# State-space scan layer fused with a top-two mixture of experts

A Trainium2 kernel in raw Bass, and a series of changes to it. Each change is traced through the code, then its result is given.

The kernel normalises the token rows, routes each token to two experts through one-hot matmuls, and then runs `STEPS` steps that interleave a state-space scan with expert matmuls. In a step ACT writes decays into `a_ps` and copies rows of C into `c_ps`, Pool forms `u`, DVE scans into `h` and weighs it into `hc`, and PE sums `hc` into `y_ps`. In the same step PE, ACT and Pool prepare one eighth of the next sequence, gather expert rows into the two buffers of `xg`, and scatter weighted expert outputs from the two buffers of `o_sb`. Every engine has its own instruction stream, and hand-counted semaphores order all of them, often started at 1 so that a first wait passes. All PSUM work uses one tensor, `bank`, whose eight banks are shared by views over time.

## The inputs

The reference program's inputs, by name, type and shape:

~~~text
L0_attn_x: float32 [16, 1024, 256]
L0_attn_log_A: float32 [256, 32]
L0_attn_B_w: float32 [32, 256]
L0_attn_B_b: float32 [32]
L0_attn_C_w: float32 [32, 256]
L0_attn_C_b: float32 [32]
L0_attn_D_skip: float32 [256]
L0_attn_dt_w: float32 [256, 256]
L0_attn_dt_b: float32 [256]
L0_ffn_wg: float32 [256, 8]
L0_ffn_w1: float32 [8, 256, 1024]
L0_ffn_b1: float32 [8, 1024]
L0_ffn_w2: float32 [8, 1024, 256]
L0_ffn_b2: float32 [8, 256]
~~~

## The kernel

This version passes the check below. Parts that the changes do not touch are left out, as marked.

~~~python
from contextlib import ExitStack
import concourse.bass as bass
from concourse import mybir
ALU = mybir.AluOpType
ACT = mybir.ActivationFunctionType
AX = mybir.AxisListType.X
F32 = mybir.dt.float32
BF16 = mybir.dt.bfloat16
I32 = mybir.dt.int32
P = 128
EPS = 1e-5
def ssm_moe(nc, x, log_a, bc_wt, bc_b, d_skip, dt_wt, dt_b, wg, w1, b1_t, w2, b2,
            ident_d, upper_d, emin_d, iota_d, tokval_d, rsum_d, out):
    B, S, D = x.shape
    T = B * S
    N = log_a.shape[1] // 2
    R = 4
    RD = P // R
    NJ = N // R
    NQ = D // RD
    E, _, H = w1.shape
    CAP = 2 * T // E
    NT = T // P
    KD = D // P
    HALF = S // 2
    TB = HALF // P
    NG = 8
    HPB = N // NG
    STEPS = B * 2 * HPB
    SPE = STEPS // E
    SPS = 2 * HPB
    JPS = 2
    GPP = NQ // 2
    G = 4
    U = 4
    NGRP = NT // G
    HC = H // P
    SL = 2 * T // STEPS
    SJ = SL // P
    Q = S // NG
    LPE = CAP // P
    ROT = 2
    BIG = float(1 << 20)
    xf = x.rearrange("b s d -> (b s) d")
    outf = out.rearrange("b s d -> (b s) d")
    xn_d = nc.dram_tensor("xn_rows", [T, D + 2], F32, kind="Internal").ap()
    bc_d = nc.dram_tensor("bc_rows", [4 * 2 * N, S], F32, kind="Internal").ap()
    dt_d = nc.dram_tensor("dt_rows", [2 * D, S], F32, kind="Internal").ap()
    b2_d = nc.dram_tensor("b2_rows", [3, E * D], BF16, kind="Internal").ap()
    dtx_d = nc.dram_tensor("dtx_rows", [2 * D, S], F32, kind="Internal").ap()
    def groups(a):
        return a.rearrange("(i j p) d -> i p j d", p=P, j=G)
    with ExitStack() as ctx:
        def sb(name, shape, dt=F32):
            return ctx.enter_context(nc.sbuf_tensor(name, shape, dt))
        def sem(name):
            return ctx.enter_context(nc.semaphore(name))
        bank = ctx.enter_context(nc.psum_tensor("bank", [P, 8, 512], F32))
# ... lines 59 to 80 left out
        b2_rest = sb("b2_rest", [P, E * D // P])
        b2_cut = sb("b2_cut", [P, 3, E * D // P], BF16)
        w1_sb = sb("w1_sb", [P, KD, H])
        w2_sb = sb("w2_sb", [P, HC, D])
        HR = NG
        h = sb("h", [P, HR, S])
        bstat = sb("bstat", [P, G, 6])
        mv = sb("mv", [P, 2, G, 2])
        rstd = sb("rstd", [P, 2, G])
        eps_c = sb("eps_c", [P, 1])
        b_sb = sb("b_sb", [P, 2, S])
        c_sb = sb("c_sb", [P, 2, S])
        dt = sb("dt", [P, GPP, S])
        dtx = sb("dtx", [P, GPP, S])
        xt_in = dt[:].rearrange("p a t -> p (a t)").rearrange("p (a j d) -> p a j d", a=U, d=D)
        xn = h[:, 0:GPP].rearrange("p a t -> p (a t)").rearrange("p (a j d) -> p a j d", a=U, d=D)
        logit, pos, oh0, oh1 = (dtx[:, i, :].rearrange("p (i e) -> p i e", e=E) for i in range(4))
        oh = [oh0, oh1]
        HB = 4
# ... lines 100 to 106 left out
        OHB = 8
        oh_c = hc[:, 4:8].bitcast(BF16).rearrange("p a t -> p (a t)").rearrange("p (s i c r) -> p s i c r", s=2, c=E * LPE, r=2)
        gates = sb("gates", [P, NT, 2])
        UB = 4
        u = sb("u", [P, UB, S])
        lt_sb = u[:, 0, 0:G * P]
        oh_p, oh_low, oh_high = (u[:, i, :].bitcast(BF16).rearrange("p (s i c r) -> p s i c r", s=2, c=P, r=2)
# ... lines 114 to 139 left out
        o_sb = sb("o_sb", [P, 2, SJ, D])
        y_ps = bank[:, 0:2, :]
        a_ps = [bank[:, 2 + 2 * i:4 + 2 * i, :].rearrange("p b c -> p (b c)") for i in range(2)]
        c_ps = bank[:, 6, :]
# ... lines 144 to 155 left out
        b2_out = sem("b2_out")
        b2_in = sem("b2_in")
        bc_filled = sem("bc_filled")
        x_in = [sem(f"x_in{i}") for i in range(U)]
        stats_done = sem("stats_done")
        aggr_done = sem("aggr_done")
        std_done = sem("std_done")
        rstd_done = sem("rstd_done")
        xn_done = sem("xn_done")
        xn_out = [sem(f"xn_out{i}") for i in range(U)]
        xr_in = [sem(f"xr_in{i}") for i in range(2)]
        xr_turned = sem("xr_turned")
        rows_done = sem("rows_done")
        wg_ready = sem("wg_ready")
        base_out = sem("base_out")
        sk_used = sem("sk_used")
        turned = sem("turned")
        xnt_done = sem("xnt_done")
        lt_copied = sem("lt_copied")
# ... lines 175 to 194 left out
        c_in = [sem(f"c_in{i}") for i in range(2)]
        dt_in = [sem(f"dt_in{i}") for i in range(4)]
        dtx_in = [sem(f"dtx_in{i}") for i in range(4)]
        dt_st = sem("dt_st")
        dtx_st = sem("dtx_st")
        b_st = sem("b_st")
        w1_in = sem("w1_in")
        w2_in = sem("w2_in")
        xg_in = sem("xg_in")
        xg_first = sem("xg_first")
        gidx_done = sem("gidx_done")
        sidx_done = sem("sidx_done")
        o_scattered = sem("o_scattered")
        fill_done = sem("fill_done")
        evac_done = sem("evac_done")
        xgt_filled = sem("xgt_filled")
        xgt_done = sem("xgt_done")
        c_ready = sem("c_ready")
        a_ready = sem("a_ready")
        u_ready = sem("u_ready")
        scan_done = sem("scan_done")
        hc_done = sem("hc_done")
        nsum_done = sem("nsum_done")
        gate_mul = sem("gate_mul")
        gate_ready = sem("gate_ready")
# ... lines 220 to 225 left out
        v_done = sem("v_done")
        za_done = sem("za_done")
        ze_done = sem("ze_done")
        l_done = sem("l_done")
        dt_done = sem("dt_done")
        prep_done = sem("prep_done")
        FD = HC // 2
        NPR = NG // 2
        FS = FD + SJ
        TURNED0, XNT0, SCAN0, NSUM0 = U, 2, UB, 2
        NBASE = B
        OHQ = 2 * NT // OHB // NG
        OHP = OHB // 2
        def settle(eng):
            eng.sem_inc(waits_passed, 1)
        def long_loop(eng, n=E):
            return nc.Fori(0, n, engines=bass.OrderedEngineSet([eng.engine]), hint_back_edge=True)
        def start_at_one(eng, *sems):
            for s in sems:
                eng.sem_inc(s, 1)
        block = ctx.enter_context(nc.Block())
        @block.sync
        def _(sp):
            start_at_one(sp, *xn_out, b_st, dt_st, dtx_st, xr_turned)
            x_g, xn_g = groups(xf), groups(xn_d[:, 0:D])
            def load_x(par, grp):
                sp.dma_start(xt_in[:, par], x_g[bass.ds(grp, 1)].rearrange("a p j d -> (a p) j d")).then_inc(x_in[par], 16)
# ... lines 253 to 263 left out
            def rows_out(pos, grp, r):
                sp.wait_ge(xn_done, pos + 2)
                sp.dma_start(xn_g[bass.ds(grp, 1)].rearrange("a p j d -> (a p) j d"),
                             xn[:, r]).then_inc(xn_out[r], 16)
            with long_loop(sp, NGRP // U - 2) as ii:
                for r in range(U):
                    rows_out(ii * U + r, ii * U + r + U, r)
# ... lines 271 to 281 left out
            def load_w1(e):
                src = w1[bass.ds(e, 1)].rearrange("a (k p) h -> p (a k) h", p=P)
                sp.dma_start(w1_sb[:], src).then_inc(w1_in, 16)
            def load_w2(e):
                src = w2[bass.ds(e, 1)].rearrange("a (c p) d -> p (a c) d", p=P)
                sp.dma_start(w2_sb[:], src).then_inc(w2_in, 16)
            def load_bc(dst, sem_in, row, jj):
                first = jj // (2 * NG) % 4 * 2 * N + row + jj % NG * R
                src = bc_d[bass.ds(first, R), :].unsqueeze(0).to_broadcast([RD, R, S])
                sp.dma_start(dst, src).then_inc(sem_in, 16)
            def load_b(buf, jj):
                load_bc(b_sb[:, buf, :], b_in[buf], N, jj)
            def load_c(buf, jj):
                load_bc(c_sb[:, buf, :], c_in[buf], 0, jj)
            def load_group(dst, src_d, sem_in, par, gh, gp):
                src = src_d[(par * NQ + gh * GPP + gp) * RD:(par * NQ + gh * GPP + gp + 1) * RD, :]
                sp.dma_start(dst[:, gp, :], src.unsqueeze(1).to_broadcast([RD, R, S])).then_inc(sem_in, 16)
            def load_dt(par, gh, gp):
                load_group(dt, dt_d, dt_in[gp], par, gh, gp)
            def load_dtx(par, gh, gp):
                load_group(dtx, dtx_d, dtx_in[gp], par, gh, gp)
            def store_bc(p, slot, q):
                sp.dma_start(bc_d[bass.ds(slot * 2 * N, 2 * N), bass.ds(q * Q, Q)], bcv[:]).then_inc(b_st, 16)
            def rows_of(t, par, q):
                return t[bass.ds(par * D, D), bass.ds(q * Q, Q)].rearrange("(k p) t -> p k t", p=P)
            def store_dt(p, par, q):
                sp.wait_ge(dt_done, p + 2)
                settle(sp)
                sp.dma_start(rows_of(dt_d, par, q), dt_n[:]).then_inc(dt_st, 16)
            def store_dtx(p, par, q):
                sp.wait_ge(prep_done, p + 2)
                settle(sp)
                sp.dma_start(rows_of(dtx_d, par, q), dtx_n[:]).then_inc(dtx_st, 16)
            def load_rows(buf, seq, q):
                sp.dma_start(xr[:, buf, :], xn_d[bass.ds(seq * S + q * Q, Q), 0:D]).then_inc(xr_in[buf], 16)
            rows = T // NBASE
            def base(i):
                sp.dma_start(outf[i * rows:(i + 1) * rows].rearrange("(p r) d -> p (r d)", p=P),
                             xf[i * rows:(i + 1) * rows].rearrange("(p r) d -> p (r d)", p=P)).then_inc(base_out, 16)
# ... lines 321 to 368 left out
                    def next_dtx(gp):
                        sp.wait_ge(u_ready, st * NPR + 2 + gp // 2 + 2)
                        settle(sp)
                        sp.wait_ge(dtx_st, 16 * NG * (b + gh + 1) + 1)
                        settle(sp)
                        load_dtx(npar, ngh, gp)
# ... lines 375 to 386 left out
                    def next_c(j):
                        sp.wait_ge(c_ready, 4 * st + (1 if j == 1 else 3) + 2)
                        settle(sp)
                        load_c(j, 2 * st + 2 - j)
# ... lines 391 to 428 left out
            for i in range(2):
                sp.wait_ge(b_in[i], 16 * (STEPS + 1))
                sp.wait_ge(c_in[i], 16 * (STEPS + 1))
            for gp in range(GPP):
                sp.wait_ge(dt_in[gp], 16 * (2 * B + 1))
                sp.wait_ge(dtx_in[gp], 16 * (2 * B + 1))
            sp.wait_ge(b_st, 16 * (NG + 2 + STEPS) + 1)
            sp.wait_ge(dt_st, 16 * (NG + 1 + STEPS) + 1)
            sp.wait_ge(dtx_st, 16 * (NG + 1 + STEPS) + 1)
            sp.wait_ge(xr_in[0], 16 * (STEPS // 2 + 1))
            sp.wait_ge(xr_in[1], 16 * (STEPS // 2))
        @block.tensor
        def _(pe):
            def turn(dst, src, start):
                return pe.matmul(dst, src, ident[:], start=start, stop=True, is_transpose=True, skip_group_check=True)
# ... lines 444 to 446 left out
            def turn_group(pos):
                pe.wait_ge(xn_done, pos + 2)
                pe.wait_ge(xnt_done, pos - 1 + XNT0)
                for k in range(KD):
                    for j in range(G):
                        mm = turn(bank[:, 2 * (pos % 2) + k, j * P:(j + 1) * P], xn[:, pos % U, j, k * P:(k + 1) * P], True)
                mm.then_inc(turned, 1)
            def logits(n):
                pe.wait_ge(xnt_done, U * (n + 1) + XNT0)
                pe.wait_ge(lt_copied, n)
                w = P // U
# ... lines 458 to 462 left out
            def turn_logits(n):
                pe.wait_ge(lt_copied, n + 1)
                pe.wait_ge(lg_copied, n)
                for j in range(G):
                    mm = turn(bank[:, 5, j * P:(j + 1) * P], lt_sb[:, j * P:(j + 1) * P], True)
                mm.then_inc(lt_turned, 1)
# ... lines 469 to 482 left out
            def prep_bc(par, q):
                for k in range(KD):
                    src = xnt[:, bass.ds(par, 1), k, bass.ds(q * Q, Q)].rearrange("p a t -> p (a t)")
                    mm = pe.matmul(bc_ps, bcw[:, k, :], src, start=(k == 0), stop=(k == KD - 1))
                return mm
            def prep(p, par, q):
                pe.wait_ge(bcv_done, p)
                prep_z(par, q).then_inc(prep_filled, 1)
                prep_bc(par, q).then_inc(bc_filled, 1)
# ... lines 492 to 498 left out
            def map_batch(n, o):
                pe.wait_ge(oh_ready, n + 1)
                pe.wait_ge(low_ready, n + 1)
                for r in range(OHB):
                    i, k = r // 2, r % 2
                    pe.matmul(map_low, oh_low[:, o % 2, i, :, k], oh_c[:, o % 2, i, :, k],
                              start=False, stop=True, skip_group_check=True)
                    mm = pe.matmul(map_high, oh_high[:, o % 2, i, :, k], oh_c[:, o % 2, i, :, k],
                                   start=False, stop=True, skip_group_check=True)
                mm.then_inc(oh_used, 1)
            pe.wait_ge(weights_in, 16 * 8)
# ... lines 510 to 514 left out
            pe.wait_ge(map_cleared, 1)
            with long_loop(pe, NG - 2) as q:
                prep(q + 2, 0, q + 2)
                for o in range(OHQ):
# ... lines 519 to 525 left out
            def turn_slots(dst, buf):
                for kk in range(KD):
                    for j in range(SJ):
                        mm = turn(dst[:, kk, j * P:(j + 1) * P], xg[:, buf, j, kk * P:(kk + 1) * P], True)
                mm.then_inc(xgt_filled, 1)
            def sum_states(th):
                for c in range(GPP):
                    mm = pe.matmul(y_ps[c * RD:(c + 1) * RD, th, :], rsum[:], hc[:, GPP * th + c, :],
                                   start=False, stop=True, skip_group_check=True, tile_position=(0, c * RD))
                mm.then_inc(nsum_done, 1)
            def turn_y(th):
                for tb in range(TB):
                    mm = turn(y_ps[:, th, tb * P:(tb + 1) * P],
                              y_t[:, th, :].rearrange("c (p j) -> c j p", j=TB)[:, tb, :], True)
                mm.then_inc(yt_turned, 1)
            def add_skip(par, gh, th):
                pe.matmul(y_ps[:, th, :], dskip_m[:, gh, :],
                          xnt[:, bass.ds(par, 1), gh, th * HALF:(th + 1) * HALF].rearrange("p a t -> p (a t)"),
                          start=True, stop=True, skip_group_check=True).then_inc(sk_used, 1)
            pe.wait_ge(xg_first, 16 * SJ)
            turn_slots(first_turn_ps, 0)
            with long_loop(pe) as e:
                for st_e in range(SPE):
                    b, s = e * (SPE // SPS) + st_e // SPS, st_e % SPS
                    st = b * SPS + s
                    gh, ng = s // HPB, s % HPB
                    hf = 2 * b + gh
                    ex = e + st_e // (SPE - ROT)
                    def free(f):
                        pe.wait_ge(evac_done, st * FS + f + 1)
                        settle(pe)
# ... lines 557 to 567 left out
                    def moe_down(j):
# ... lines 569 to 571 left out
                        for c in range(HC):
                            pe.matmul(m_ps[:, j, :], ht[:, c, j * P:(j + 1) * P], w2_sb[:, c, :],
                                      start=(c == 0), stop=False)
                        pe.matmul(m_ps[:, j, :], ones_h[:], b2_parts[:, bass.ds(ex * D, D)],
                                  start=False, stop=True).then_inc(fill_done, 1)
                    def quad(i):
                        pe.wait_ge(hc_done, st * 4 + i + 2)
                        sum_states(i % 2)
                    par, q = (b + 1 + (s + 2) // NG) % 2, (s + 2) % NG
                    def prepare_bc():
                        pe.wait_ge(rows_done, st)
                        pe.wait_ge(hc_done, st * 4 + 2)
                        settle(pe)
                        prep_bc(par, q).then_inc(bc_filled, 1)
                    def prepare_z():
                        pe.wait_ge(hc_done, st * 4 + 3)
                        settle(pe)
                        prep_z(par, q).then_inc(prep_filled, 1)
                    def turn_rows():
                        pe.wait_ge(xr_in[s % 2], 16 * (e * (SPE // 2) + st_e // 2 + 1))
# ... lines 592 to 596 left out
                    def y_turned(th):
                        pe.wait_ge(yt_ready, 2 * hf + th + 1)
                        turn_y(th)
                    def skip(th):
                        pe.wait_ge(y_evac, 2 * hf + th + 2)
                        settle(pe)
                        add_skip(b % 2, gh, th)
# ... lines 604 to 606 left out
                    quad(0)
                    moe_up(2)
                    if ng == 0:
                        y_turned(0)
                    prepare_z()
                    moe_up(3)
                    if ng == 0:
                        skip(0)
                    quad(1)
                    pe.wait_ge(xg_in, 16 * SJ * (st + 1))
                    pe.wait_ge(hc_done, st * 4 + 4)
                    turn_slots(turn_ps, (s + 1) % 2)
                    if ng == 0:
                        y_turned(1)
                    moe_down(0)
                    quad(2)
                    turn_rows()
                    if ng == 0:
                        skip(1)
                    moe_down(1)
                    quad(3)
            for th in range(2):
                pe.wait_ge(hc_done, STEPS * 4 + th + 2)
                sum_states(th)
                pe.wait_ge(yt_ready, 2 * 2 * B + th + 1)
                turn_y(th)
        @block.scalar
        def _(act):
            start_at_one(act, evac_done, a_ready, c_ready, y_evac, gate_ready, rows_done)
            act.sem_inc(xnt_done, XNT0)
            act.wait_ge(setup_dve, 1)
            act.wait_ge(aggr_done, 1)
            def std(par):
                return act.activation(rstd[:, par, :], mv[:, par, :, 1], ACT.Sqrt, bias=eps_c[:, 0:1])
            def turned_out(pos):
                act.wait_ge(turned, pos + 1 + TURNED0)
                act.wait_ge(logits_done, pos // U)
                act.activation(xnt_part[pos % U], bank[:, 2 * (pos % 2):2 * (pos % 2) + 2, :], ACT.Copy).then_inc(xnt_done, 1)
            def logits_copy(n):
                act.wait_ge(logits_done, n + 1)
                act.wait_ge(lt_turned, n)
                act.activation(lt_sb, bank[:, 4, :], ACT.Copy).then_inc(lt_copied, 1)
            def logits_out(n):
                act.wait_ge(lt_turned, n + 1)
                first = (n + 1) * U % NGRP * G
                act.activation(logit[:, first:first + U * G, :].rearrange("p (i j) e -> p i j e", j=G),
                               bank[:, 5, :].rearrange("p (j i c) -> p i j c", j=G, i=U)[:, :, :, 0:E],
                               ACT.Copy).then_inc(lg_copied, 1)
# ... lines 655 to 671 left out
            def evac_z(p, buf):
                act.wait_ge(dt_done, p)
                for g in range(KD):
                    ins = act.activation(zv[:, buf, g, :], z_ps[:, g * Q:(g + 1) * Q], ACT.Identity, bias=dtb[:, g:g + 1])
                return ins
            def evac_bc(p):
                act.wait_ge(b_st, 16 * p + 1)
                return act.activation(bcv[:], bc_ps, ACT.Identity, bias=bcb[:, 0:1])
            def evac_prep(p, buf):
                act.wait_ge(prep_filled, p + 1)
                act.wait_ge(bc_filled, p + 1)
                evac_z(p, buf).then_inc(v_done, 1)
                evac_bc(p).then_inc(bcv_done, 1)
            def softplus(p, buf):
                act.activation(za[:], zv[:, buf], ACT.Abs).then_inc(za_done, 1)
                act.wait_ge(za_done, p + 1)
                act.activation(ze[:], za[:], ACT.Exp, scale=-1.0).then_inc(ze_done, 1)
                act.activation(zv[:, buf], zv[:, buf], ACT.Relu)
            def log_part(p, buf):
                act.wait_ge(ze_done, p + 1)
                act.activation(zl[:, buf], ze[:], ACT.Ln, bias=1.0).then_inc(l_done, 1)
            def low_part(n, buf):
                act.wait_ge(ohp_done, n + 1)
                act.activation(oh_low[:, buf].rearrange("p i c r -> p (i c r)"),
                               oh_p[:, buf].rearrange("p i c r -> p (i c r)"), ACT.Copy,
                               scale=tokval[:, 0:1]).then_inc(low_ready, 1)
            def first_prep(p):
                evac_prep(p, p % 2)
                act.wait_ge(v_done, p + 1)
                softplus(p, p % 2)
                log_part(p, p % 2)
# ... lines 703 to 708 left out
            act.dma_start(xn_d[:, D:D + 2].rearrange("(i p) d -> p i d", p=P), gates[:]).then_inc(gates_out, 16)
            with long_loop(act, NG // 2) as qq:
                for i in range(2):
                    q = qq * 2 + i
                    for o in range(OHQ):
                        low_part(q * OHQ + o, o % 2)
# ... lines 715 to 721 left out
            def decay(k, col):
                act.activation(a_ps[k % 2], dt[:, k % GPP, :], ACT.Exp, scale=a_neg[:, col:col + 1]).then_inc(a_ready, 1)
            def slots_in(src, turned):
                act.wait_ge(xgt_filled, turned)
                act.activation(xgt[:], src, ACT.Copy).then_inc(xgt_done, 1)
                act.wait_ge(xgt_done, turned)
            def y_down(th, value):
                act.wait_ge(nsum_done, value)
                act.activation(y_t[:, th, :], y_ps[:, th, :], ACT.Copy).then_inc(yt_ready, 1)
            def y_up(th, gh, turned):
                act.wait_ge(yt_turned, turned)
                act.activation(y_sb[:, th * TB:(th + 1) * TB, gh * P:(gh + 1) * P],
                               y_ps[:, th, :].rearrange("p (j d) -> p j d", d=P), ACT.Copy).then_inc(y_evac, 1)
            act.wait_ge(gate_out, 2)
            act.wait_ge(zeroed, 3)
# ... lines 737 to 744 left out
            with long_loop(act) as e:
                for st_e in range(SPE):
# ... lines 747 to 752 left out
                    def filled(f):
                        act.wait_ge(fill_done, st * FS + f + 1)
                        settle(act)
# ... lines 756 to 762 left out
                    def bc_out():
                        act.wait_ge(bc_filled, p + 1)
                        evac_bc(p).then_inc(bcv_done, 1)
                        act.wait_ge(bcv_done, p + 1)
                    def z_out():
                        act.wait_ge(prep_filled, p + 1)
                        evac_z(p, s % 2).then_inc(v_done, 1)
                        act.wait_ge(v_done, p + 1)
                    def rows_turned():
                        rpar, rq = (b + 1 + (s + 3) // NG) % 2, (s + 3) % NG
                        act.wait_ge(xr_turned, st + 2)
                        settle(act)
                        act.activation(xnt[:, bass.ds(rpar, 1), :, rq * Q:(rq + 1) * Q].rearrange("p a k t -> p (a k) t"),
                                       row_ps, ACT.Copy).then_inc(rows_done, 1)
                    def down_out(j):
                        if j == 0:
                            act.wait_ge(gate_ready, st + 2)
                        filled(FD + j)
                        act.activation(o_sb[:, s % 2, j, :], m_ps[:, j, :], ACT.Copy,
                                       scale=gate[:, j:j + 1]).then_inc(evac_done, 1)
                    def c_copy(i):
                        if i == 0:
                            act.wait_ge(rows_done, st + 2)
                            act.wait_ge(c_in[1], 16 * (st + 2))
                            act.wait_ge(hc_done, 4 * st + 5)
                        else:
                            if i == 2:
                                act.wait_ge(c_in[0], 16 * (st + 1))
                            act.wait_ge(hc_done, 4 * st + i + 1)
                        j, th = (0 if i in (2, 3) else 1), i % 2
                        act.activation(c_ps, c_sb[:, j, th * HALF:(th + 1) * HALF], ACT.Copy).then_inc(c_ready, 1)
                    def gates_in():
                        for j in range(SJ):
                            ins = act.activation(gate2[:, j:j + 1], xg[:, s % 2, j, D + 1:D + 2], ACT.Copy,
                                                 scale=slot_k[:, bass.ds((st + ROT) * SJ + j, 1), 1])
                        ins.then_inc(gate_mul, 1)
                        act.wait_ge(gate_mul, st + 1)
                        settle(act)
                        for j in range(SJ):
                            ins = act.activation(gate[:, j:j + 1], xg[:, s % 2, j, D:D + 1], ACT.Identity,
                                                 scale=slot_k[:, bass.ds((st + ROT) * SJ + j, 1), 0], bias=gate2[:, j:j + 1])
                        ins.then_inc(gate_ready, 1)
                    def lay_gather():
                        act.wait_ge(xg_in, 16 * SJ * (st + 1))
                        settle(act)
                        act.activation(gidx[:], slot_tok[:, bass.ds((st + ROT + 2) * SJ + SJ, SJ)], ACT.Copy).then_inc(gidx_done, 1)
                    def lay_scatter():
                        act.wait_ge(o_scattered, 16 * SJ * (st + 1))
                        settle(act)
                        act.activation(sidx[:], slot_dst[:, bass.ds((st + ROT + 1) * SJ, SJ)], ACT.Copy).then_inc(sidx_done, 1)
                    for k in range(NG):
                        tk, ts = (k + 2) % NG, s + (k + 2) // NG
                        tng, tgh = ts % HPB, ts // HPB % 2
                        if k == 3:
                            z_out()
                            c_copy(2)
                        if tng == 0 and tk < GPP:
                            act.wait_ge(dt_in[tk], 16 * (2 * b + ts // HPB + 1))
                        if k == 7:
                            rows_turned()
                        act.wait_ge(scan_done, st * NG + k + 1 + SCAN0)
                        decay(tk, (JPS * tng + tk // GPP) * NQ + tgh * GPP + tk % GPP)
                        if k == 0:
# ... lines 826 to 829 left out
                        if k == 1:
                            up_out(1)
                            if ng == 0:
                                y_down(0, 4 * st + 1 + NSUM0)
                        if k == 2:
                            up_out(2)
# ... lines 836 to 840 left out
                        if k == 4:
                            up_out(3)
                            if ng == 0:
                                y_down(1, 4 * st + 2 + NSUM0)
                            slots_in(turn_ps, st + 2)
                            act.wait_ge(v_done, p + 1)
# ... lines 847 to 854 left out
                        if k == 7:
                            c_copy(0)
                            down_out(1)
                            lay_scatter()
            act.wait_ge(hc_done, 4 * STEPS + 2)
            act.activation(c_ps, c_sb[:, 1, HALF:S], ACT.Copy).then_inc(c_ready, 1)
            act.wait_ge(y_out, 16 * B)
            for th in range(2):
                y_down(th, 4 * STEPS + th + 1 + NSUM0)
                y_up(th, 1, 2 * 2 * B + th + 1)
        @block.gpsimd
        def _(pool):
# ... lines 867 to 886 left out
            def dt_sum(p, buf):
                pool.wait_ge(l_done, p + 1)
                pool.wait_ge(dt_st, 16 * p + 1)
                pool.wait_ge(prep_done, p + 1)
                settle(pool)
                pool.tensor_tensor(dt_n[:], zv[:, buf], zl[:, buf], ALU.add).then_inc(dt_done, 1)
            def dtx_part(p, par, q):
# ... lines 894 to 896 left out
                pool.tensor_tensor(dtx_n[:], dt_n[:],
                                   xnt[:, bass.ds(par, 1), :, bass.ds(q * Q, Q)].rearrange("p a k t -> p (a k) t"),
                                   ALU.mult).then_inc(prep_done, 1)
            with pool.Fori(0, NG) as q:
                dtx_part(q, 0, q)
            dtx_part(NG, 1, 0)
            def gather(nx, buf, j):
# ... lines 904 to 908 left out
                pool.indirect_dma_start(xg[:, buf, j, :], None, xn_d, rows,
                                        bounds_check=T - 1, oob_is_err=False).then_inc(xg_in, 16)
            def scatter(st, buf, j, added):
                if j == 0:
                    pool.wait_ge(sidx_done, st + 1)
                    pool.wait_ge(evac_done, st * FS + 1)
                    if added is not None:
                        pool.wait_ge(y_out, 16 * added)
                    settle(pool)
                rows = bass.IndirectOffsetOnAxis(ap=sidx[:, j:j + 1], axis=0)
                pool.indirect_dma_start(outf, rows, o_sb[:, buf, j, :], None, bounds_check=T - 1, oob_is_err=False,
                                        compute_op=ALU.add).then_inc(o_scattered, 16)
            out_y = outf.rearrange("(b h p j) d -> b p h (j d)", b=B, h=2, p=P)
            y_rows = y_sb[:].rearrange("p (h j) d -> p h (j d)", h=2)
            def add_y(seq, h0, h1):
                pool.dma_start(out_y[bass.ds(seq, 1), :, h0:h1].rearrange("a p h x -> (a p) h x"),
                               y_rows[:, h0:h1], accum_op=ALU.add).then_inc(y_out, 16)
            pool.wait_ge(gates_out, 16)
            pool.wait_ge(map_ready, 1)
            for j in range(SJ):
                rows = bass.IndirectOffsetOnAxis(ap=slot_tok[:, (ROT + 1) * SJ + j:(ROT + 1) * SJ + j + 1], axis=0)
                pool.indirect_dma_start(xg[:, 0, j, :], None, xn_d, rows,
                                        bounds_check=T - 1, oob_is_err=False).then_inc(xg_first, 16)
            pool.tensor_copy(gidx[:], slot_tok[:, (ROT + 2) * SJ:(ROT + 3) * SJ]).then_inc(gidx_done, 2)
            pool.tensor_copy(sidx[:], slot_dst[:, 0:SJ]).then_inc(sidx_done, 1)
            pool.wait_ge(base_out, 16 * NBASE)
            pool.wait_ge(zeroed, 2)
            with long_loop(pool) as e:
                for st_e in range(SPE):
                    b, s = e * (SPE // SPS) + st_e // SPS, st_e % SPS
                    st = b * SPS + s
                    gh, ng = s // HPB, s % HPB
                    hf = 2 * b + gh
                    adds = gh == 0 and ng == 1
                    for m in range(NPR):
                        j, gp = m // 2, 2 * (m % 2)
                        if gp == 0:
                            pool.wait_ge(b_in[j], 16 * (st + 1))
                        if ng == 0 and m < 2:
                            for g in (gp, gp + 1):
                                pool.wait_ge(dtx_in[g], 16 * (hf + 1))
                        pool.wait_ge(scan_done, st * NG + 2 * m + 1 - UB + 1 + SCAN0)
                        pool.tensor_tensor(u[:, gp:gp + 2, :], dtx[:, gp:gp + 2, :],
                                           b_sb[:, j, :].unsqueeze(1).to_broadcast([P, 2, S]), ALU.mult).then_inc(u_ready, 1)
                        if m == 0 and adds:
                            pool.wait_ge(y_evac, 2 * hf + 3)
                            pool.wait_ge(o_scattered, 16 * SJ * st)
                            settle(pool)
                            add_y((b + B - 1) % B, 0, 2)
                        if m == 0:
                            gather(st + 1, (s + 1) % 2, 0)
                        if m == (1 if adds else 0):
                            gather(st + 1, (s + 1) % 2, 1)
                        if m == 1:
                            dt_sum(NG + 1 + st, (s + 1) % 2)
                            dtx_part(NG + 1 + st, (b + 1 + (s + 1) // NG) % 2, (s + 1) % NG)
                        if m >= 2:
                            scatter(st, (s + 1) % 2, m - 2, b + 1 if adds else None)
            for j in range(SJ):
                scatter(STEPS, 1, j, None)
            pool.wait_ge(o_scattered, 16 * SJ * (STEPS + 1))
            for th in range(2):
                pool.wait_ge(y_evac, 2 * 2 * B + th + 2)
                add_y(B - 1, th, th + 1)
            pool.wait_ge(y_out, 16 * (B + 2))
            pool.wait_ge(xg_in, 16 * SJ * STEPS)
        @block.vector
        def _(dve):
            start_at_one(dve, xn_done, hc_done, dt_done)
            seq = [0]
            def link(ins):
                seq[0] += 1
                ins.then_inc(dve_seq, 1)
                dve.wait_ge(dve_seq, seq[0])
            dve.memset(eps_c[:], EPS)
# ... lines 984 to 987 left out
            def stats(par):
                for j in range(G):
                    ins = dve.bn_stats(bstat[:, j, :], xt_in[:, par, j, :])
                return ins
            def aggr(par):
                for j in range(G):
                    ins = dve.bn_aggr(mv[:, par, j, :], bstat[:, j, :])
                return ins
# ... lines 996 to 998 left out
            aggr(0).then_inc(aggr_done, 1)
            with long_loop(dve, NGRP // U) as ii:
                for r in range(U):
                    grp, s2 = ii * U + r, r % 2
# ... lines 1003 to 1013 left out
                    dve.wait_ge(xn_out[r], 16 * ii + 1)
                    dve.wait_ge(turned, grp - U + 1 + TURNED0)
                    for j in range(G):
                        ins = dve.tensor_scalar(xn[:, r, j, :], xt_in[:, r, j, :], mv[:, s2, j, 0:1],
# ... lines 1018 to 1028 left out
            for k in range(2):
# ... lines 1030 to 1034 left out
                if k == 0:
                    link(dve.scalar_tensor_tensor(out=logit, in0=oh[0], scalar=-3.0e38, in1=logit,
                                                  op0=ALU.mult, op1=ALU.add))
                dve.sem_inc(gate_in, 1)
            dve.tensor_tensor(e2, mx[1], mx[0], ALU.subtract).then_inc(gate_in, 1)
            def prep_dt(p, buf):
                dve.wait_ge(l_done, p + 1)
                dve.wait_ge(dt_st, 16 * p + 1)
                dve.wait_ge(prep_done, p + 1)
                dve.scalar_tensor_tensor(out=dt_n[:], in0=zv[:, buf], scalar=0.0, in1=zl[:, buf],
                                         op0=ALU.max, op1=ALU.add).then_inc(dt_done, 1)
            prep_dt(0, 0)
            tot = bank[:, 2:4, :].rearrange("p b c -> p (b c)").rearrange("p (i e) -> p i e", e=E)
            before = bank[:, 0:2, :].rearrange("p b c -> p (b c)").rearrange("p (i e) -> p i e", e=E)
            for k in range(2):
# ... lines 1050 to 1059 left out
                link(dve.tensor_reduce(loc[k], logit, AX, ALU.add))
                dve.sem_inc(gate_out, 1)
                link(dve.tensor_copy(tmp_i, loc[k]))
                link(dve.tensor_scalar(tmp_i2, tmp_i, LPE - 1, None, ALU.bitwise_and))
# ... lines 1064 to 1070 left out
                link(dve.tensor_tensor(col[:, k, :], col[:, k, :], idx[k], ALU.add))
            dve.sem_inc(dtx_free, 1)
            prep_dt(1, 1)
            dve.wait_ge(setup_act, 3)
            link(dve.tensor_scalar(mx[0], e2, 1.0, None, ALU.add))
# ... lines 1076 to 1082 left out
            link(dve.tensor_copy(col_h[:], col_f))
            dve.sem_inc(oh_used, 2)
            def wide(t, n):
                return t[:, 0:n, :].unsqueeze(1).to_broadcast([P, OHP, n, 2])
            def pairs(t, g, n):
                return t[:, bass.ds(g * OHB, OHB)].rearrange("p (i r) -> p i r", r=2).unsqueeze(2).to_broadcast([P, OHP, n, 2])
            def one_hots(q):
                for o in range(OHQ):
                    g, buf = q * OHQ + o, o % 2
                    dve.wait_ge(oh_used, g + 1)
                    settle(dve)
                    dve.tensor_tensor(oh_p[:, buf], wide(iota_pair, P), pairs(prt_h, g, P), ALU.is_equal).then_inc(ohp_done, 1)
                    dve.tensor_tensor(oh_c[:, buf], wide(iota_pair, E * LPE), pairs(col_h, g, E * LPE), ALU.is_equal)
                    dve.wait_ge(ohp_done, g + 1)
                    dve.tensor_tensor(oh_high[:, buf], oh_p[:, buf], pairs(num_h, g, P), ALU.mult).then_inc(oh_ready, 1)
            with long_loop(dve, NG // 2 - 1) as qq:
                for i in range(2):
                    one_hots(qq * 2 + i)
                    prep_dt(qq * 2 + i + 2, i)
            one_hots(NG - 2)
            prep_dt(NG, 0)
            one_hots(NG - 1)
            dve.wait_ge(oh_used, 2 * NT // OHB + 2)
            dst, tok = slot_dst[:, SJ:SJ + E * LPE], slot_tok[:, SJ:SJ + E * LPE]
            link(dve.tensor_scalar(map_f[:], map_high, float(P), -1.0, ALU.mult, ALU.add))
            link(dve.tensor_tensor(map_f[:], map_f[:], map_low, ALU.add))
            link(dve.tensor_copy(tok, map_f[:]))
            dve.tensor_scalar(tok, tok, T - 1, None, ALU.bitwise_and).then_inc(map_ready, 1)
            dve.wait_ge(map_ready, 1)
            dve.tensor_scalar(slot_k[:, 0:E * LPE, 0], map_f[:], float(T), None, ALU.is_lt)
            dve.tensor_scalar(slot_k[:, 0:E * LPE, 1], map_f[:], float(T), None, ALU.is_ge)
# ... lines 1114 to 1118 left out
            link(dve.tensor_copy(slot_dst[:, SJ + E * LPE:SJ + E * LPE + ROT * SJ], slot_dst[:, SJ:SJ + ROT * SJ]))
            link(dve.tensor_copy(slot_k[:, E * LPE:E * LPE + ROT * SJ, :], slot_k[:, 0:ROT * SJ, :]))
            def weigh(st, i):
                j, th = (0 if i in (2, 3) else 1), i % 2
                dve.wait_ge(c_ready, 4 * st + i + 2)
                dve.wait_ge(nsum_done, 4 * st + i - 1 + NSUM0)
                dve.wait_ge(scan_done, st * NG + (4 if j == 0 else 0) + SCAN0)
                dve.tensor_tensor(hc[:, GPP * th:GPP * (th + 1), :], h[:, GPP * j:GPP * (j + 1), th * HALF:(th + 1) * HALF],
                                  c_ps.unsqueeze(1).to_broadcast([P, GPP, HALF]), ALU.mult).then_inc(hc_done, 1)
            dve.memset(y_ps.rearrange("p b c -> p (b c)"), 0.0).then_inc(nsum_done, NSUM0)
            dve.wait_ge(zeroed, 3)
            dve.sem_inc(scan_done, SCAN0)
            with dve.Fori(0, STEPS) as st:
                for k in range(NG):
                    if k % 2 == 0:
                        dve.wait_ge(u_ready, st * NPR + k // 2 + 2)
                    dve.wait_ge(a_ready, st * NG + k + 2)
                    if k % GPP == 0:
                        dve.wait_ge(hc_done, 4 * st + (1 if k == 0 else 3))
                    dve.tensor_tensor_scan(h[:, k, :], a_ps[k % 2], u[:, k % UB, :], 0.0,
                                           ALU.mult, ALU.add).then_inc(scan_done, 1)
                    if k % 2 == 0:
                        weigh(st, k // 2)
            weigh(STEPS, 0)
            weigh(STEPS, 1)
def kernel(**inputs):
    import numpy as np
    import concourse.bacc as bacc
    from concourse.bass_utils import run_bass_kernel_spmd
    g = {n: np.asarray(a) for n, a in inputs.items()}
    x = g["L0_attn_x"]
    D = x.shape[2]
    N = g["L0_attn_log_A"].shape[1]
    E, H = g["L0_ffn_b1"].shape
    T = x.shape[0] * x.shape[1]
# ... lines 1154 to 1157 left out
    arrays = {
# ... lines 1159 to 1172 left out
        "emin_d": np.tile(np.arange(E, dtype=np.float32) - E, (P, 1)),
        "iota_d": np.tile(np.arange(E * lpe, dtype=np.float32), (P, 1)),
# ... lines 1175 to 1177 left out
    arrays = {n: np.ascontiguousarray(a) for n, a in arrays.items()}
    nc = bacc.Bacc("TRN2", target_bir_lowering=False, num_devices=1)
    args = [nc.dram_tensor(n, a.shape, mybir.dt.from_np(a.dtype), kind="ExternalInput").ap() for n, a in arrays.items()]
    out = nc.dram_tensor("out_rows", x.shape, F32, kind="ExternalOutput").ap()
# ... lines 1182 to 1185 left out
~~~

## The check

Each version is built for the chip and then run in the instruction-level simulator with its race detector on. The run must end, and the outputs must be finite and agree with the reference within bounds. A version can fail by a data race (a PSUM bank conflict among them), a semaphore race, a deadlock, NaN or inf, wrong values, a read of memory that it has not written, or a refusal by the build. The simulator fills memory that was never written with NaN and refuses most reads of bytes that still belong to an earlier tile.

## Change 1, to the kernel above

~~~diff
--- before.py
+++ after.py
@@ -782,7 +782,6 @@
                                        scale=gate[:, j:j + 1]).then_inc(evac_done, 1)
                     def c_copy(i):
                         if i == 0:
-                            act.wait_ge(rows_done, st + 2)
                             act.wait_ge(c_in[1], 16 * (st + 2))
                             act.wait_ge(hc_done, 4 * st + 5)
                         else:
~~~

The change removes the ACT engine's wait on `rows_done` at `st + 2` from the first branch of `c_copy`. Two things are to be checked: whether `prep_bc` still reads its block of `xnt` only after `rows_turned` has finished writing it, and whether the copy into `c_ps` still starts only once the read of `row_ps` just before it can no longer be disturbed.

`prepare_bc` in step `st` reads block `(s + 2) % NG`, which `rows_turned` wrote in step `st - 1`. That write lifts `rows_done`, which starts at 1, to `st + 1`, while PE waits for `st`. Its other wait, `hc_done` at `st * 4 + 2`, leads through `weigh(st, 0)` and `c_ready` to `c_copy(0)` of step `st - 1`. That copy no longer waits on `rows_done`, so the order rests on ACT's queue alone.

At `k == 7` ACT issues `rows_turned`, a `decay`, then `c_copy(0)`. `c_ps` is all of bank 6. The view `row_ps` stands in a line left out, but the removed wait, which held the write of `c_ps` back until `row_ps` had been read, implies that it shares that bank. The remaining waits reach back to older ACT work: `scan_done` for scan 7 needs the decay issued at k = 5, and `hc_done` at `4 * st + 5` is `weigh(st, 3)`, fed by a copy ahead of `rows_turned`.

Nothing orders the write of `c_ps` after the read of `row_ps`: a data race. On the chip a 1024-column decay separates the two, and neighbouring ACTIVATEs overlap by only about 93 ns (the Trainium skill, ScalarE: Activation LUTs), so the two should not meet there, but the detector asks for a semaphore.

Verdict: it fails with a data race.

Result: the version failed with a data race.

~~~text
RaceCondition: Single-core race (core 0)
WRITE(bank) without proper synchronization with prior op READ(bank) which is Activation instruction #228, but this WRITE is only synchronized with Activation instructions through #223.
Prior Instruction I-5730 : ACT Activation out=[dt.float32@xnt_set+2432:[[4096, 128], [1024, 2], [1, 128]]] in=[dt.float32@bank_set+3072:[[4096, 128], [1, 256]], 0, 1, 0] func=ActivationFunctionType.Copy  update:S[rows_done]++1
Current Instruction I-5741 : ACT Activation wait:S[hc_done]>=R[Activation_tmp_5738] out=[dt.float32@bank_set+3072:[[4096, 128], [1, 512]]] in=[dt.float32@c_sb_set+1024:[[2048, 128], [1, 512]], 0, 1, 0] func=ActivationFunctionType.Copy  update:S[c_ready]++1
~~~

## Change 2, to the kernel above

~~~diff
--- before.py
+++ after.py
@@ -162,6 +162,8 @@
         std_done = sem("std_done")
         rstd_done = sem("rstd_done")
         xn_done = sem("xn_done")
+        shift_done = sem("shift_done")
+        xn_act = sem("xn_act")
         xn_out = [sem(f"xn_out{i}") for i in range(U)]
         xr_in = [sem(f"xr_in{i}") for i in range(2)]
         xr_turned = sem("xr_turned")
@@ -232,7 +234,8 @@
         FD = HC // 2
         NPR = NG // 2
         FS = FD + SJ
-        TURNED0, XNT0, SCAN0, NSUM0 = U, 2, UB, 2
+        TURNED0, XNT0, SCAN0, NSUM0, XNA0 = U, 2, UB, 2, 2
+        GV = G // 2
         NBASE = B
         OHQ = 2 * NT // OHB // NG
         OHP = OHB // 2
@@ -579,7 +582,7 @@
                         sum_states(i % 2)
                     par, q = (b + 1 + (s + 2) // NG) % 2, (s + 2) % NG
                     def prepare_bc():
-                        pe.wait_ge(rows_done, st)
+                        pe.wait_ge(rows_done, st + 1)
                         pe.wait_ge(hc_done, st * 4 + 2)
                         settle(pe)
                         prep_bc(par, q).then_inc(bc_filled, 1)
~~~

The change declares two semaphores and two constants that the code shown does not use, and raises the `rows_done` wait in `prepare_bc` from `st` to `st + 1`. Two things are to be checked: whether `rows_done` can reach `st + 1` without work that PE issues after `prepare_bc`, and whether the kernel's semaphores, with `shift_done` and `xn_act` added, still fit the core's supply.

`rows_done` starts at 1 and gains one per `rows_turned`, so `st + 1` is the increment of step `st - 1`; in step 0 it is already there. The wait beside it, `hc_done` at `st * 4 + 2`, is `weigh(st, 0)`, since `hc_done` also starts at 1. That `weigh` waits for `c_ready` at `4 * st + 2`, the copy by `c_copy(0)` in step `st - 1`, and that copy waits for `rows_done` at `(st - 1) + 2`, again `st + 1`. The neighbouring wait could therefore never pass before the new threshold was met. The raised wait needs nothing that PE issues after `prepare_bc`.

The printed code names 91 semaphores, list members counted: 64 in printed declarations and 27 more in waits and increments. Two more make 93, and a NeuronCore has 256 (the Trainium skill, Trainium Architecture — The Big Picture). `XNA0` and `GV` are Python numbers and emit no instruction. The supply holds, and the order of all memory accesses is what it was.

Verdict: it passes the check.

Result: the version passed the check.

## Change 3, to the kernel above

~~~diff
--- before.py
+++ after.py
@@ -201,7 +201,6 @@
         w1_in = sem("w1_in")
         w2_in = sem("w2_in")
         xg_in = sem("xg_in")
-        xg_first = sem("xg_first")
         gidx_done = sem("gidx_done")
         sidx_done = sem("sidx_done")
         o_scattered = sem("o_scattered")
@@ -542,7 +541,7 @@
                 pe.matmul(y_ps[:, th, :], dskip_m[:, gh, :],
                           xnt[:, bass.ds(par, 1), gh, th * HALF:(th + 1) * HALF].rearrange("p a t -> p (a t)"),
                           start=True, stop=True, skip_group_check=True).then_inc(sk_used, 1)
-            pe.wait_ge(xg_first, 16 * SJ)
+            pe.wait_ge(xg_in, 16 * SJ)
             turn_slots(first_turn_ps, 0)
             with long_loop(pe) as e:
                 for st_e in range(SPE):
@@ -782,7 +781,6 @@
                                        scale=gate[:, j:j + 1]).then_inc(evac_done, 1)
                     def c_copy(i):
                         if i == 0:
-                            act.wait_ge(rows_done, st + 2)
                             act.wait_ge(c_in[1], 16 * (st + 2))
                             act.wait_ge(hc_done, 4 * st + 5)
                         else:
@@ -792,6 +790,8 @@
                         j, th = (0 if i in (2, 3) else 1), i % 2
                         act.activation(c_ps, c_sb[:, j, th * HALF:(th + 1) * HALF], ACT.Copy).then_inc(c_ready, 1)
                     def gates_in():
+                        act.wait_ge(xg_in, 16 * SJ * (st + 1))
+                        settle(act)
                         for j in range(SJ):
                             ins = act.activation(gate2[:, j:j + 1], xg[:, s % 2, j, D + 1:D + 2], ACT.Copy,
                                                  scale=slot_k[:, bass.ds((st + ROT) * SJ + j, 1), 1])
@@ -803,11 +803,11 @@
                                                  scale=slot_k[:, bass.ds((st + ROT) * SJ + j, 1), 0], bias=gate2[:, j:j + 1])
                         ins.then_inc(gate_ready, 1)
                     def lay_gather():
-                        act.wait_ge(xg_in, 16 * SJ * (st + 1))
+                        act.wait_ge(xg_in, 16 * SJ * (st + 2))
                         settle(act)
                         act.activation(gidx[:], slot_tok[:, bass.ds((st + ROT + 2) * SJ + SJ, SJ)], ACT.Copy).then_inc(gidx_done, 1)
                     def lay_scatter():
-                        act.wait_ge(o_scattered, 16 * SJ * (st + 1))
+                        act.wait_ge(o_scattered, 16 * SJ * (st + 2))
                         settle(act)
                         act.activation(sidx[:], slot_dst[:, bass.ds((st + ROT + 1) * SJ, SJ)], ACT.Copy).then_inc(sidx_done, 1)
                     for k in range(NG):
@@ -928,11 +928,12 @@
             for j in range(SJ):
                 rows = bass.IndirectOffsetOnAxis(ap=slot_tok[:, (ROT + 1) * SJ + j:(ROT + 1) * SJ + j + 1], axis=0)
                 pool.indirect_dma_start(xg[:, 0, j, :], None, xn_d, rows,
-                                        bounds_check=T - 1, oob_is_err=False).then_inc(xg_first, 16)
+                                        bounds_check=T - 1, oob_is_err=False).then_inc(xg_in, 16)
             pool.tensor_copy(gidx[:], slot_tok[:, (ROT + 2) * SJ:(ROT + 3) * SJ]).then_inc(gidx_done, 2)
             pool.tensor_copy(sidx[:], slot_dst[:, 0:SJ]).then_inc(sidx_done, 1)
             pool.wait_ge(base_out, 16 * NBASE)
             pool.wait_ge(zeroed, 2)
+            pool.sem_inc(o_scattered, 16 * SJ)
             with long_loop(pool) as e:
                 for st_e in range(SPE):
                     b, s = e * (SPE // SPS) + st_e // SPS, st_e % SPS
@@ -952,7 +953,7 @@
                                            b_sb[:, j, :].unsqueeze(1).to_broadcast([P, 2, S]), ALU.mult).then_inc(u_ready, 1)
                         if m == 0 and adds:
                             pool.wait_ge(y_evac, 2 * hf + 3)
-                            pool.wait_ge(o_scattered, 16 * SJ * st)
+                            pool.wait_ge(o_scattered, 16 * SJ * (st + 1))
                             settle(pool)
                             add_y((b + B - 1) % B, 0, 2)
                         if m == 0:
@@ -966,12 +967,12 @@
                             scatter(st, (s + 1) % 2, m - 2, b + 1 if adds else None)
             for j in range(SJ):
                 scatter(STEPS, 1, j, None)
-            pool.wait_ge(o_scattered, 16 * SJ * (STEPS + 1))
+            pool.wait_ge(o_scattered, 16 * SJ * (STEPS + 2))
             for th in range(2):
                 pool.wait_ge(y_evac, 2 * 2 * B + th + 2)
                 add_y(B - 1, th, th + 1)
             pool.wait_ge(y_out, 16 * (B + 2))
-            pool.wait_ge(xg_in, 16 * SJ * STEPS)
+            pool.wait_ge(xg_in, 16 * SJ * (STEPS + 1))
         @block.vector
         def _(dve):
             start_at_one(dve, xn_done, hc_done, dt_done)
~~~

The change counts the first gather on `xg_in`, starts `o_scattered` at `16 * SJ`, shifts several waits, adds one in `gates_in`, and drops the `rows_done` wait from `c_copy`. Two things are to be checked: whether PE's in-loop `turn_slots` reads `xg` only after the gather for `st + 1` has landed, and whether `prep_bc` reads `xnt` only after `rows_turned` has written it.

The first two gathers now add 32 to `xg_in`, and each step's gathers add 32. PE's wait in the loop is still `16 * SJ * (st + 1)`, which the first pair and the gathers of steps before `st` already supply. The gather for `st + 1` brings the count to `16 * SJ * (st + 2)`, so this wait alone is one gather short.

`prep_bc` reads the block written one step before and waits for `rows_done` at `st`, one short. Without the wait in `c_copy`, ACT's queue order alone remains between `rows_turned` and `c_copy(0)`. No semaphore orders the write of `c_ps` by `c_copy(0)` after the read of `row_ps` in the same bank.

A third place is met before these. PE's preamble waits for `xg_in` at 32. The step-0 gathers into buffer 1 use indices Pool copied itself, so they can be in flight with the first pair: four transfers, 64 increments. The 16 engines of a transfer post separately, so 32 can be reached with rows of `xg[:, 0]` missing when `turn_slots(first_turn_ps, 0)` reads them. This semaphore race stands ahead of PE's loop, and the other places lie inside step work.

Verdict: it fails with a semaphore race.

Result: the version failed with a semaphore race.

~~~text
SemaphoreRace: PE (I-3003) waits for semaphore $166 xg_in >= 32, which can be met by Pool (I-8636) (incremented it to 16), Pool (I-8639) (incremented it to 32) and also by Pool (I-8681) (incremented it to 48), Pool (I-8684) (incremented it to 64): on hardware the wait may pass after either.
~~~

## Change 4, to the kernel above

This one passes the check and is taken as given; a later change starts from it.

~~~diff
--- before.py
+++ after.py
@@ -579,7 +579,7 @@
                         sum_states(i % 2)
                     par, q = (b + 1 + (s + 2) // NG) % 2, (s + 2) % NG
                     def prepare_bc():
-                        pe.wait_ge(rows_done, st)
+                        pe.wait_ge(rows_done, st + 1)
                         pe.wait_ge(hc_done, st * 4 + 2)
                         settle(pe)
                         prep_bc(par, q).then_inc(bc_filled, 1)
@@ -1095,13 +1095,11 @@
                     dve.tensor_tensor(oh_c[:, buf], wide(iota_pair, E * LPE), pairs(col_h, g, E * LPE), ALU.is_equal)
                     dve.wait_ge(ohp_done, g + 1)
                     dve.tensor_tensor(oh_high[:, buf], oh_p[:, buf], pairs(num_h, g, P), ALU.mult).then_inc(oh_ready, 1)
-            with long_loop(dve, NG // 2 - 1) as qq:
-                for i in range(2):
-                    one_hots(qq * 2 + i)
-                    prep_dt(qq * 2 + i + 2, i)
-            one_hots(NG - 2)
-            prep_dt(NG, 0)
-            one_hots(NG - 1)
+            for q in range(NG):
+                one_hots(q)
+                if q < NG - 1:
+                    prep_dt(q + 2, q % 2)
+            dve.memset(y_ps.rearrange("p b c -> p (b c)"), 0.0).then_inc(nsum_done, NSUM0)
             dve.wait_ge(oh_used, 2 * NT // OHB + 2)
             dst, tok = slot_dst[:, SJ:SJ + E * LPE], slot_tok[:, SJ:SJ + E * LPE]
             link(dve.tensor_scalar(map_f[:], map_high, float(P), -1.0, ALU.mult, ALU.add))
@@ -1125,7 +1123,6 @@
                 dve.wait_ge(scan_done, st * NG + (4 if j == 0 else 0) + SCAN0)
                 dve.tensor_tensor(hc[:, GPP * th:GPP * (th + 1), :], h[:, GPP * j:GPP * (j + 1), th * HALF:(th + 1) * HALF],
                                   c_ps.unsqueeze(1).to_broadcast([P, GPP, HALF]), ALU.mult).then_inc(hc_done, 1)
-            dve.memset(y_ps.rearrange("p b c -> p (b c)"), 0.0).then_inc(nsum_done, NSUM0)
             dve.wait_ge(zeroed, 3)
             dve.sem_inc(scan_done, SCAN0)
             with dve.Fori(0, STEPS) as st:
~~~

## Change 5, to the kernel above

~~~diff
--- before.py
+++ after.py
@@ -87,6 +87,7 @@
         bstat = sb("bstat", [P, G, 6])
         mv = sb("mv", [P, 2, G, 2])
         rstd = sb("rstd", [P, 2, G])
+        shift = sb("shift", [P, 2, G])
         eps_c = sb("eps_c", [P, 1])
         b_sb = sb("b_sb", [P, 2, S])
         c_sb = sb("c_sb", [P, 2, S])
@@ -579,7 +580,7 @@
                         sum_states(i % 2)
                     par, q = (b + 1 + (s + 2) // NG) % 2, (s + 2) % NG
                     def prepare_bc():
-                        pe.wait_ge(rows_done, st)
+                        pe.wait_ge(rows_done, st + 1)
                         pe.wait_ge(hc_done, st * 4 + 2)
                         settle(pe)
                         prep_bc(par, q).then_inc(bc_filled, 1)
~~~

The change allocates a small SBUF tensor, `shift`, that the code shown does not use, and raises the `rows_done` wait in `prepare_bc` from `st` to `st + 1`. Two things are to be checked: whether the SBUF allocations still fit with `shift` among them, and whether `rows_done` can reach `st + 1` at every step without work that PE issues after `prepare_bc`.

`shift` is `[P, 2, G]` in F32: 2 × 4 × 4 bytes, 32 bytes per partition. With `S` at 1024, `h` takes 32 KiB per partition, `dt`, `dtx` and `u` 16 KiB each, and `b_sb` and `c_sb` 8 KiB each. With `HC` at 8, `w1_sb` and `w2_sb` add 8 KiB each, and `o_sb` 4 KiB. These come to 116 KiB, against about 208 KiB usable on trn2, which leaves about 92 KiB for the tensors whose lines are left out. The tensor is a separate allocation and overlays no view, so its 32 bytes alias no live buffer and are unlikely to exhaust the partition.

`rows_done` starts at 1 and gains one per `rows_turned`, so `st + 1` marks the write of step `st - 1`, and step 0 passes at once. The wait after it, `hc_done` at `st * 4 + 2`, stands for `weigh(st, 0)`. This waits for `c_ready` at `4 * st + 2`, raised by `c_copy(0)` of step `st - 1`, and that copy waits for `rows_done` at `(st - 1) + 2`, the same `st + 1`. Whenever the second wait can pass, the first already can, so no circle through later PE work arises.

Verdict: it passes the check.

Result: the version passed the check.

## Change 6, on top of change 4

~~~diff
--- before.py
+++ after.py
@@ -579,7 +579,7 @@
                         sum_states(i % 2)
                     par, q = (b + 1 + (s + 2) // NG) % 2, (s + 2) % NG
                     def prepare_bc():
-                        pe.wait_ge(rows_done, st + 1)
+                        pe.wait_ge(rows_done, st)
                         pe.wait_ge(hc_done, st * 4 + 2)
                         settle(pe)
                         prep_bc(par, q).then_inc(bc_filled, 1)
~~~

The change lowers the `rows_done` wait in `prepare_bc` from `st + 1` to `st`. Two things are to be checked: whether the `hc_done` wait beside it, through `weigh`, `c_ready` and the `rows_done` wait in `c_copy`, orders `prep_bc` after the `rows_turned` write of the same block of `xnt`, and whether the blocks read in the first steps are written before the loop.

`prepare_bc` reads block `(s + 2) % NG`, and `rows_turned` in step `st - 1` writes it, since its `rq` is `(s - 1 + 3) % NG`. That write raises `rows_done` from `st` to `st + 1`, so a wait for `st` alone would be one short. `hc_done` at `st * 4 + 2` is `weigh(st, 0)`, which waits for `c_ready` at `4 * st + 2`. Copies and weighs alternate, because each copy waits for the `weigh` that used the one before, so that count is `c_copy(0)` of step `st - 1`. It waits for `rows_done` at `(st - 1) + 2`, exactly the increment of that write. The semaphore chain orders write before read.

For `prepare_bc`, only step 0 reads a block that no earlier step of the loop wrote: block 2 of parity 1. `turned_out` fills four parts `xnt_part[pos % U]` of 2 × 512 columns, 4096 in all, the size of `xnt` with two parities, `KD` of 2 and 1024 positions. `logits(n)` opens with `pe.wait_ge(xnt_done, U * (n + 1) + XNT0)`, so PE has waited for all four parts before its loop. Step 1 reads block 3, written in step 0.

Verdict: it passes the check.

Result: the version passed the check.
